# A change to a kernel

A Trainium2 kernel in raw Bass. Each change is traced through the code before it is run; then its result is given, and at the end why.

## The inputs

From the reference program:

~~~python
kernel_name = 'mk_decoder_postln_d1_seqx_r8_066f24'
~~~

The reference program's inputs, by name, type and shape:

~~~text
x: float32 [4, 256, 256]
ctx_512: float32 [4, 256, 64]
L0_attn_w_qkv: float32 [768, 256]
L0_attn_b_qkv: float32 [768]
L0_attn_w_out: float32 [256, 256]
L0_attn_b_out: float32 [256]
L0_xattn_W0: float32 [8, 64, 32]
L0_xattn_a_self0: float32 [8, 32]
L0_xattn_a_neigh0: float32 [8, 32]
L0_xattn_b0: float32 [8, 32]
L0_xattn_W1: float32 [8, 256, 32]
L0_xattn_a_self1: float32 [8, 32]
L0_xattn_a_neigh1: float32 [8, 32]
L0_xattn_b1: float32 [8, 32]
L0_ffn_gate_w: float32 [16, 256]
L0_ffn_expert_gate_w: float32 [16, 176, 256]
L0_ffn_expert_up_w: float32 [16, 176, 256]
L0_ffn_expert_down_w: float32 [16, 256, 176]
L0_ffn_shared_gate_w: float32 [704, 256]
L0_ffn_shared_up_w: float32 [704, 256]
L0_ffn_shared_down_w: float32 [256, 704]
L0_ffn_shared_expert_gate_w: float32 [1, 256]
~~~

## The kernel

This version passes the check below. Parts that the changes do not touch are left out, as marked.

~~~python
import concourse.bass as bass
from concourse import mybir
from contextlib import ExitStack
B, T, D = 4, 256, 256
P = 128
NT = T // P
KD = D // P
NH, DH = 16, 16
# ... lines 9 to 15 stand in the diff
NF = -(-(NE * FE + FS) // P)
NTT = B * NT
# ... lines 18 to 22 left out
CAUSAL = P + T
SMX = 3 * DH + 2
BLOCKS = ((0, 0), (1, 0), (0, 1), (1, 1), (2, 0), (3, 0), (2, 1), (3, 1))
UNITS = 8 * len(BLOCKS)
# ... lines 27 to 47 stand in the diff
    def mark(self, ins):
        ins.then_inc(self.sem, 1)
        self.n += 1
    def wait(self):
        self.eng.wait_ge(self.sem, self.n)
    def link(self, ins):
        self.mark(ins)
        self.wait()
def decoder_layer(nc, xT, x, ctxT, wqkvT, bqkv, woT, bo, W0f, W0r, A0, b0, W1f, W1r, A1, b1,
# ... lines 57 to 61 left out
    AX = mybir.AxisListType
    ctx = ExitStack()
    with ctx:
        def sb(name, shape, dt=f32):
            return ctx.enter_context(nc.sbuf_tensor(name, shape, dt))
        def sem(name):
            return ctx.enter_context(nc.semaphore(name))
        PS = ctx.enter_context(nc.psum_tensor("PS", [P, 8, 512], f32))
# ... lines 70 to 78 left out
        identf = sb("identf", [P, P])
# ... lines 80 to 84 left out
        t2 = sb("t2", [P, NT, 2 * D])
# ... lines 86 to 92 stand in the diff
        negm2 = sb("negm2", [P, NT, 2 * NH], f32r)
        negmT = sb("negmT", [2 * NH, T], f32r)
        pT = sb("pT", [P, PTS, CAUSAL])
        sums = sb("sums", [P, 2, 512])
        orec = sb("orec", [P, NT, NH])
        o_sb = sb("o_sb", [P, NT, D])
# ... lines 99 to 105 stand in the diff
        rstd = sb("rstd", [P, NT])
        mhalf = sb("mhalf", [P, NTT])
# ... lines 108 to 111 left out
        WC = D + 2 * GH
        w0c = sb("w0c", [CF, WC])
        w0h = sb("w0h", [CF, WC], f32r)
        w0l = sb("w0l", [CF, WC], f32r)
# ... lines 116 to 122 stand in the diff
        feat = sb("feat", [P, 2, NT, GH, GO])
        st2 = sb("st2", [P, NT, 4, GH], f32r)
        nsT = sb("nsT", [P, 2, 2 * T], f32r)
        al = sb("al", [P, ALS, 2, T])
        aT = sb("aT", [P, ATS, 4, P])
# ... lines 128 to 137 stand in the diff
        x2T_hi = sb("x2T_hi", [P, KD, B * T], f32r)
        x2T_lo = sb("x2T_lo", [P, KD, B * T], f32r)
        gw_sb = sb("gw_sb", [P, KD, NGP])
        gw_hi = sb("gw_hi", [P, KD, NGP], f32r)
        gw_lo = sb("gw_lo", [P, KD, NGP], f32r)
# ... lines 143 to 151 stand in the diff
        combp = sb("combp", [P, NTT, SLOT], bf16)
        combT = sb("combT", [3 * NG, B * T], bf16)
        WJ = 4 * P + D
# ... lines 155 to 162 left out
        ctx_hi = hid_hi[0:CF, :, :].rearrange("p a c -> p (a c)").rearrange("p (b n) -> p b n", n=T)
# ... lines 164 to 176 stand in the diff
            sc_ps st2_ready stT_ps stT_ready feat_ps feat_ready z_ready z_copied lr_done v_masked
            alpha_ready aT_ps aT_even aT_odd gpv_done gacc_copied gfeat_ps gneg_ready gexp_ready gh_ready ghT_ps ghT_ready
            logit_ps logit_copied logits_turned gate_centered gate_exp comb_ready combT_ps combT_ready
            w_loaded0 w_loaded1 w_split wd_split pool_step g_ready u_ready c_ready silu_done u_used c_used hid_rounded hid_ready
            down_done var3_ready rstd3_ready out_ready out_stored dve_step""".split()
        S = {n: sem(n) for n in names}
# ... lines 183 to 188 left out
        def _(sp):
            def load_x(i, after):
                sp.wait_ge(S["proj_ps"], after)
                sp.dma_start(xT_sb[:], xT[i]).then_inc(S["xT_loaded"], 16)
            def load_residual(i):
                sp.wait_ge(S["y_used"], i)
                sp.dma_start(xres[:], x[i]).then_inc(S["xres_loaded"], 16)
            def place_maxima(i):
                sp.wait_ge(S["negmT_ready"], i + 1)
# ... lines 198 to 204 stand in the diff
                sp.dma_start(gsel[:, slot, :], gate_sel[j]).then_inc(S[f"w_loaded{slot}"], 16)
            sp.dma_start(xT_sb[:], xT[0]).then_inc(S["xT_loaded"], 16)
            for dst, src in ((rope_sb[:], rope_cs), (identf[:], ident), (maskq[:], causal_q)):
                sp.dma_start(dst, src).then_inc(S["tables_loaded"], 16)
            for dst, src in ((stage_n, node_onehot), (reset_sb[:], scan_reset)):
                sp.dma_start(dst, src).then_inc(S["consts_loaded"], 16)
            for b in range(B):
                sp.dma_start(ctx_sb[:, b, :], ctxT[b]).then_inc(S["ctx_loaded"], 16)
            sp.dma_start(xres[:], x[0]).then_inc(S["xres_loaded"], 16)
            for dst, src in ((w1r_sb[:], W1r), (a1_sb[:], A1), (w1c[:, :, 0:D], W1f)):
# ... lines 215 to 222 stand in the diff
            place_maxima(2)
            load_residual(3)
            place_maxima(3)
            sp.wait_ge(S["pv_done"], 4 * B)
# ... lines 227 to 233 left out
            for t in range(NTT):
                sp.wait_ge(S["out_ready"], t + 1)
                sp.dma_start(out[t], y3[:, t, :]).then_inc(S["out_stored"], 16)
            sp.wait_ge(S["out_stored"], 16 * NTT)
        @block.gpsimd
        def _(pool):
            def padding(a):
# ... lines 241 to 246 stand in the diff
            vflat = vaug[:, :, :, :, :].rearrange("p a t h v -> p (a t h) v")
            pool.memset(vflat[:, :, DH:DH + 1], 1.0).then_inc(S["setup_zero"], 1)
            pool.memset(vflat[:, :, DH + 1:VS], 0.0).then_inc(S["setup_zero"], 1)
            pool.wait_ge(S["tables_loaded"], 16 * 3)
            pool.tensor_copy(identb[:], identf[:]).then_inc(S["identb_ready"], 1)
# ... lines 252 to 258 left out
            def split_keys(i, t):
                pool.wait_ge(S["rot_ready"], NT * i + t + 1)
                kv = k3[:, t, :].rearrange("p (h s) -> p h s", s=SLOT)
                src = rot[:, t, NH:2 * NH, :]
                pool.tensor_copy(kv[:, :, 0:DH], src).then_inc(S["k3_hi"], 1)
                pool.tensor_copy(kv[:, :, DH:2 * DH], src)
# ... lines 265 to 270 stand in the diff
                                   ALU.add).then_inc(S["xb_ready"], 1)
            def mask_pair(i, a):
                pool.wait_ge(S["exp_done"], 8 * i + a + 1)
                h = 2 * a % PTS
                blocks = pT[:, h:h + 2, 0:2 * P]
                pool.affine_select(blocks, blocks, [[0, 2], [0, 2], [1, P]], ALU.is_ge, 0.0, base=0,
                                   channel_multiplier=-1).then_inc(S["masked"], 1)
# ... lines 278 to 287 left out
            def split_weights(j, slot, nth, fresh=False):
# ... lines 289 to 291 left out
                split_part(slice(0, 4 * P), j, slot, 1, "w_split", fresh)
                if not fresh:
                    pool.wait_ge(S["down_done"], NCH * (j - 1))
# ... lines 295 to 318 stand in the diff
                if n in EXPS_AT:
                    i, first, end = EXPS_AT[n]
                    for a in range(first, end):
# ... lines 322 to 347 left out
        def _(act):
# ... lines 349 to 355 left out
            act.dma_start(gw_sb[:], gwT).then_inc(S["router_w_loaded"], 16)
            act.wait_ge(S["consts_loaded"], 16 * 2)
            act.wait_ge(S["spread_zero"], 1)
            for t in range(NT):
                act.activation(onehot[0:2 * GH, :, t * P:(t + 1) * P], stage_n, ACT.Copy).then_inc(S["sel_ready"], 1)
# ... lines 361 to 368 stand in the diff
                if a >= 4:
                    act.wait_ge(S["pv_done"], 4 * i + (a - 4) // 2 + 1)
                elif i:
                    act.wait_ge(S["pv_done"], 4 * (i - 1) + 2 + a // 2 + 1)
                base = 0 if i else a % 2 * 4
# ... lines 374 to 381 left out
            def features(b):
                act.wait_ge(S["feat_ps"], b + 1)
                act.activation(feat[:, BLOCKS[b][0] % 2, :, :, :].rearrange("p t h o -> p (t h o)"), PS[:, 3, :],
                               ACT.Copy).then_inc(S["feat_ready"], 1)
            def copy_scores(n):
                act.wait_ge(S["z_ready"], n + 1)
                if n >= ALS:
                    act.wait_ge(S["aT_ps"], n - ALS + 1)
                act.activation(al[:, n % ALS, :, :].rearrange("p r c -> p (r c)"), PS[:, 4 + n % 2, :],
                               ACT.Copy).then_inc(S["z_copied"], 1)
# ... lines 392 to 399 left out
            def turned_alpha(n):
                act.wait_ge(S["aT_ps"], n + 1)
                if n >= ATS:
                    act.wait_ge(S["gpv_done"], (n - ATS) // 4 + 1)
                act.activation(aT[:, n % ATS, :, :], PS[:, 6, :].rearrange("p (a c) -> p a c", c=P),
                               ACT.Copy).then_inc(S["aT_odd"], 1)
# ... lines 406 to 416 left out
            for n in range(8):
                turned_qk(0, n)
            for a in range(8):
# ... lines 420 to 450 stand in the diff
                    attention_out(HEADS_AT[n])
# ... lines 452 to 458 left out
                    feature_sums(n // 8 - 1)
# ... lines 460 to 466 stand in the diff
                act.wait_ge(S["g_ready"], n + 1)
# ... lines 468 to 483 left out
        def _(pe):
# ... lines 485 to 493 left out
            def project_qk(i, t, bank):
                for k in range(KD):
                    mm = pe.matmul(PS[:, bank, :], xT_sb[:, k, t * P:(t + 1) * P], wqkv_sb[:, k, 0:2 * D],
                                   start=(k == 0), stop=(k == KD - 1))
                mm.then_inc(S["proj_ps"], 1)
            def project_v(i, bank):
                for t in range(NT):
                    for k in range(KD):
                        mm = pe.matmul(PS[:, bank, t * D:(t + 1) * D], xT_sb[:, k, t * P:(t + 1) * P],
                                       wqkv_sb[:, k, 2 * D:3 * D], start=(k == 0), stop=(k == KD - 1))
                mm.then_inc(S["proj_ps"], 1)
            def project(i, piece):
# ... lines 506 to 553 stand in the diff
                        mm = pe.matmul(PS[:, base + r, c0:c0 + P], identb[:], maskq[:],
# ... lines 555 to 561 left out
            def scoresT(i, a):
                base = 0 if i else a % 2 * 4
# ... lines 564 to 566 left out
                elif i:
                    pe.wait_ge(S["exp_done"], 8 * i + a)
                elif a >= 2:
# ... lines 570 to 585 stand in the diff
                    pe.wait_ge(S["sums_copied"], 2 * i + 1)
                c0 = q % 2 * T
                for keys in range(NT):
                    for h in range(4 * q, 4 * q + 4):
                        rows = slice(VS * (h % 4), VS * (h % 4 + 1))
# ... lines 591 to 596 left out
            def turn_sums(i):
                pe.wait_ge(S["sums_copied"], 2 * (i + 1))
                pe.wait_ge(S["exp_done"], 8 * (i + 1))
                for t in range(NT):
                    for f in range(NH // 4):
                        c0 = (f % 2) * T + t * P
                        mm = pe.transpose(PS[:, t, f * P:(f + 1) * P], sums[:, f // 2, c0:c0 + P], identf[:])
                mm.then_inc(S["sums_ps"], 1)
            def turn_heads(i):
                pe.wait_ge(S["on_ready"], i + 1)
                for t in range(NT):
                    for k in range(KD):
                        mm = pe.transpose(PS[:, 2, k * T + t * P:k * T + (t + 1) * P],
                                          o_sb[:, t, k * P:(k + 1) * P], identf[:])
                mm.then_inc(S["oT_ps"], 1)
            def output_projection(i):
                pe.wait_ge(S["oT_ready"], i + 1)
                for t in range(NT):
                    for k in range(KD):
                        mm = pe.matmul(PS[:, 0, t * D:(t + 1) * D], oT[:, k, t * P:(t + 1) * P], wo_sb[:, k, :],
                                       start=(k == 0), stop=(k == KD - 1))
                mm.then_inc(S["y_ready"], 1)
# ... lines 619 to 626 left out
            def node_scores(b):
                terms = node_terms(b)
                for t in range(NT):
                    for n, (a, w) in enumerate(terms):
                        mm = pe.matmul(PS[:, 3, t * 2 * GH:(t + 1) * 2 * GH], a(t), w(slice(D, WC)), start=(n == 0),
                                       stop=(n == len(terms) - 1), skip_group_check=True)
                mm.then_inc(S["sc_ps"], 1)
            def turn_node_scores(b):
                pe.wait_ge(S["st2_ready"], b + 1)
                for part in range(2):
                    for t in range(NT):
                        c0 = (1 - part) * T + t * P
                        src = st2[:, t, 2 * part:2 * part + 2, :].bitcast(f32).rearrange("p a h -> p (a h)")
                        mm = pe.transpose(PS[0:2 * GH, 3, c0:c0 + P], src, identf[:])
                mm.then_inc(S["stT_ps"], 1)
# ... lines 642 to 654 left out
            def spread(n):
# ... lines 656 to 662 left out
                par, bank = g % 2, 4 + n % 2
# ... lines 664 to 669 left out
            def turn_alpha(n):
# ... lines 671 to 676 stand in the diff
                mm.then_inc(S["aT_ps"], 1)
            def weigh_features(m):
                b, half = m // 2, m % 2
# ... lines 680 to 686 left out
                first = 4 * m % ATS
                for k in range(NT):
                    for h in range(4):
                        units = aT[:, first + h // 2 * 2:first + h // 2 * 2 + 2, h % 2 * 2 + k, :]
                        mm = pe.matmul(PS[GO * h:GO * (h + 1), 7, half * T:(half + 1) * T].rearrange("p (t c) -> p t c", t=NT),
                                       feat[:, g % 2, k, 4 * half + h, :], units, start=(k == 0), stop=(k == NT - 1),
                                       skip_group_check=True)
                mm.then_inc(S["gpv_done"], 1)
# ... lines 695 to 701 stand in the diff
                    pe.wait_ge(S["feat_ready"], {2: 5, 3: 6, 5: 7, 6: 8}[b])
                for a in range(4):
                    c0 = a % 2 * T + a // 2 * P
                    mm = pe.transpose(PS[:, 3, a * P:(a + 1) * P], gacc[:, c0:c0 + P], identf[:])
                mm.then_inc(S["gfeat_ps"], 1)
            def turn_layer_out(b):
                g, layer = BLOCKS[b]
                pe.wait_ge(S["gh_ready"], b + 1)
                for t in range(NT):
                    for k in range(KD):
                        src = gh[:, t, k * P:(k + 1) * P] if layer == 0 else x2[:, NT * g + t, k * P:(k + 1) * P]
# ... lines 713 to 733 left out
            turn_qk(0)
            for u in range(8):
                scores(0, u)
# ... lines 737 to 785 stand in the diff
                    turn_features(n // 8 - 1)
                if n in PREPARE_AT:
                    b = PREPARE_AT[n]
                    if b == 4:
                        pe.wait_ge(S["feat_ready"], 4)
                    else:
                        pe.wait_ge(S["logit_copied"], 1)
# ... lines 793 to 805 stand in the diff
                if n % 8 == 5 and n >= 13:
# ... lines 807 to 886 left out
        def _(dve):
            chain = Steps(dve, S["dve_step"])
            def fold_weights():
                dve.wait_ge(S["gat_fold_ps"], 1)
# ... lines 891 to 909 stand in the diff
                    dve.tensor_tensor(qk[:, piece, :], PS[:, bank, :], bqkv_sb[:, 0:2 * D], ALU.add).then_inc(S["qk_biased"], 1)
# ... lines 911 to 917 left out
            def rotate(i, t):
# ... lines 919 to 931 left out
                src = rot[:, t, 0:NH, :]
                dve.tensor_copy(qv[:, :, 0:DH], src).then_inc(S["q3_hi"], 1)
                dve.tensor_copy(qv[:, :, 2 * DH:3 * DH], src)
                dve.wait_ge(S["q3_hi"], NT * i + t + 1)
                dve.tensor_tensor(qv[:, :, DH:2 * DH], src, qv[:, :, 0:DH].bitcast(f32),
# ... lines 937 to 943 stand in the diff
            def split_maxima(i):
                dve.wait_ge(S["smax_done"], 8 * (i + 1))
                src = negm[:].rearrange("p t (a r) -> p t r a", r=2)
# ... lines 947 to 985 left out
            def split_scores(b):
                dve.wait_ge(S["sc_ps"], b + 1)
                src = PS[:, 3, 0:NT * 2 * GH].rearrange("p (t w h) -> p t w h", t=NT, h=GH)
                chain.link(dve.tensor_scalar(st2[:, :, 0:4:2, :], src, -1.0, None, ALU.mult))
                for t in range(NT):
                    ins = dve.scalar_tensor_tensor(st2[:, t, 1:4:2, :], src[:, t], -1.0, st2[:, t, 0:4:2, :].bitcast(f32),
                                                   ALU.mult, ALU.subtract)
                ins.then_inc(S["st2_ready"], 1)
# ... lines 994 to 1000 left out
            def leak(n):
                dve.wait_ge(S["z_copied"], n + 1)
                a = al[:, n % ALS, :, :].rearrange("p r c -> p (r c)")
                dve.scalar_tensor_tensor(a, PS[:, 4 + n % 2, :], 0.2, a, ALU.mult, ALU.min).then_inc(S["lr_done"], 1)
# ... lines 1005 to 1013 left out
            def turned_alpha(n):
                dve.wait_ge(S["aT_ps"], n + 1)
                if n >= ATS:
                    dve.wait_ge(S["gpv_done"], (n - ATS) // 4 + 1)
                dve.tensor_copy(aT[:, n % ATS, :, :],
                                PS[:, 6, :].rearrange("p (a c) -> p a c", c=P)).then_inc(S["aT_even"], 1)
# ... lines 1020 to 1028 left out
            def layer_out(b):
                g, layer = BLOCKS[b]
                dve.wait_ge(S["gexp_ready"], b + 1)
                ins = dve.scalar_tensor_tensor(gh[:], gneg[:], -1.0, gy[:], ALU.add, ALU.max)
# ... lines 1033 to 1038 left out
            def turned_layer_out(b):
                g, layer = BLOCKS[b]
                dve.wait_ge(S["ghT_ps"], b + 1)
                src = PS[:, 3, :].rearrange("p (k n) -> p k n", k=KD)
# ... lines 1043 to 1046 left out
                chain.link(dve.tensor_copy(hi, src))
                dve.tensor_tensor(lo, src, hi.bitcast(f32), ALU.subtract).then_inc(S["ghT_ready"], 1)
# ... lines 1049 to 1058 stand in the diff
            split_maxima(0)
# ... lines 1060 to 1083 stand in the diff
                if n % 8 == 4 and n >= 12 and BLOCKS[n // 8 - 1][1]:
# ... lines 1085 to 1090 stand in the diff
                        row_maxima(i, u)
                    if end == 8:
# ... lines 1093 to 1108 stand in the diff
                    turned_layer_out(n // 8 - 1)
# ... lines 1110 to 1123 left out
            r = chain
            dve.wait_ge(S["logits_turned"], 1)
# ... lines 1126 to 1156 stand in the diff
            for part in range(3):
                dst = combp[:, :, part * NG:(part + 1) * NG]
# ... lines 1159 to 1235 left out
    wide = []
# ... lines 1237 to 1248 left out
    half = DH // 2
# ... lines 1250 to 1297 left out
~~~

## The check

Each version is built for the chip and then run in the instruction-level simulator with its race detector on. The run must end, and the outputs must be finite and agree with the reference within bounds. A version can fail by a data race, a semaphore race, a deadlock, NaN or inf, wrong values, a read of memory that it has not written, or a refusal by the build. The simulator fills memory that was never written with NaN and refuses most reads of bytes that still belong to an earlier tile. The race detector takes semaphore waits and drains, with what follows from them, as order. Queue order serves between TensorE's matmuls and transposes, except in the row-tile case below; on another engine it does not order a compute instruction's write after an earlier compute instruction's read, whatever the distance. It also counts as data races, when nothing orders them, two engines on one PSUM bank and 32-partition quadrant, reads included; two matmuls from different row tiles of one tiling mode into one bank and quadrant; and two Pool instructions in which different Q7 cores both read or both write the same 16 partitions, the cores being counted from each operand's start partition. A wait on an engine's compute instruction covers its earlier compute instructions. Most reads of SBUF or PSUM bytes last written under another tensor's name are refused, padding included.

## Change 1, to the kernel above

~~~diff
--- before.py
+++ after.py
@@ -9,7 +9,7 @@
 SLOT = 64
 VS = 32
 CF, GH, GO = 64, 8, 32
-PTS, ALS, ATS = 8, 4, 8
+PTS, ALS, ATS = 8, 5, 8
 NE, FE, FS, TOPK = 16, 176, 704, 4
 NG = NE + 1
 NGP = NG + 1
@@ -27,21 +27,29 @@
 SLOTS = UNITS + 8
 PROJECT_AT = {5: (2, 0), 6: (2, 1), 7: (2, 2), 15: (3, 0), 16: (3, 1), 17: (3, 2)}
 ROTATE_AT = {7: (2, 0), 8: (2, 1), 18: (3, 0), 19: (3, 1)}
-TURN_AT = {0: 1, 9: 2, 26: 3}
-SCORES_AT = {0: (1, 0, 2), 1: (1, 2, 5), 2: (1, 5, 8), 10: (2, 0, 1), 11: (2, 1, 2), 12: (2, 2, 3), 13: (2, 3, 4),
-             14: (2, 4, 5), 15: (2, 5, 6), 16: (2, 6, 8), 27: (3, 0, 1), 28: (3, 1, 2), 29: (3, 2, 3), 30: (3, 3, 4),
-             31: (3, 4, 6), 32: (3, 6, 8)}
-MAXIMA_AT = {3: 1, 17: 2, 33: 3}
-EXPS_AT = {4: (1, 0, 2), 5: (1, 2, 5), 6: (1, 5, 8), 18: (2, 0, 1), 19: (2, 1, 2), 20: (2, 2, 4), 21: (2, 4, 6),
-           22: (2, 6, 8), 34: (3, 0, 2), 35: (3, 2, 4), 36: (3, 4, 6), 37: (3, 6, 8)}
-VALUES_AT = {5: (1, 0, 1), 6: (1, 1, 2), 7: (1, 2, 4), 20: (2, 0, 1), 21: (2, 1, 2), 22: (2, 2, 3), 23: (2, 3, 4),
-             35: (3, 0, 1), 36: (3, 1, 2), 37: (3, 2, 3), 38: (3, 3, 4)}
-SUMS_AT = {6: (1, 0), 7: (1, 1), 21: (2, 0), 23: (2, 1), 36: (3, 0), 38: (3, 1)}
+TURN_AT = {9: 2, 25: 3}
+SCORES_AT = {0: (1, 2, 5), 1: (1, 5, 8), 10: (2, 0, 1), 11: (2, 1, 2), 12: (2, 2, 3), 13: (2, 3, 4), 14: (2, 4, 6),
+             15: (2, 6, 8), 26: (3, 0, 1), 27: (3, 1, 2), 28: (3, 2, 3), 29: (3, 3, 4), 30: (3, 4, 6), 31: (3, 6, 8)}
+MAXIMA_AT = {2: 1, 16: 2, 32: 3}
+EXPS_AT = {3: (1, 0, 2), 4: (1, 2, 4), 5: (1, 4, 6), 6: (1, 6, 8), 17: (2, 0, 1), 18: (2, 1, 2), 19: (2, 2, 3),
+           20: (2, 3, 4), 21: (2, 4, 6), 22: (2, 6, 8), 33: (3, 0, 2), 34: (3, 2, 3), 35: (3, 3, 4), 36: (3, 4, 6),
+           37: (3, 6, 8)}
+VALUES_AT = {4: (1, 0, 1), 5: (1, 1, 2), 6: (1, 2, 3), 7: (1, 3, 4), 19: (2, 0, 1), 21: (2, 1, 2), 22: (2, 2, 3),
+             23: (2, 3, 4), 34: (3, 0, 1), 36: (3, 1, 2), 37: (3, 2, 3), 38: (3, 3, 4)}
+SUMS_AT = {5: (1, 0), 7: (1, 1), 21: (2, 0), 23: (2, 1), 36: (3, 0), 38: (3, 1)}
 HEADS_AT = {7: 1, 24: 2, 38: 3}
 OUT_AT = {7: 1, 25: 2, 39: 3}
 NORM_AT = {7: 1, 26: 2, 39: 3}
 XB_AT = {3: 1, 20: 2, 34: 3}
 PREPARE_AT = {24: 4, 32: 5}
+def score_bank(i, u):
+    if i == 0:
+        return u % 2 * 4
+    return 6 if i == 1 and u in (0, 2, 4) else 0
+def turn_bank(i, n):
+    return (0, 1, 4, 5)[n % 4] if i == 0 else n % 2 + (6 if i == 1 else 0)
+def project_bank(i, piece):
+    return piece if i == 0 else (6, 7, 6)[piece] if i == 1 else 3
 class Steps:
     def __init__(self, eng, sem):
         self.eng, self.sem, self.n = eng, sem, 0
@@ -86,7 +94,7 @@
         rot = qk[:, :, :].rearrange("p t (h d) -> p t h d", d=DH)
         q3 = sb("q3", [P, NT, NH * SLOT], f32r)
         k3 = sb("k3", [P, NT, NH * SLOT], f32r)
-        q3T = sb("q3T", [P, NH // 2, T], f32r)
+        q3T = sb("q3T", [P, 2, NH // 2, T], f32r)
         k3T = sb("k3T", [P, NH // 2, T], f32r)
         vaug = sb("vaug", [P, 2, NT, NH, VS])
         negm = sb("negm", [P, NT, NH])
@@ -99,7 +107,7 @@
         oT = sb("oT", [P, KD, T])
         xb = xres
         resid1 = sb("resid1", [P, NT, D])
-        resid2 = sb("resid2", [P, NT, D])
+        resid2 = resid1
         stats = sb("stats", [P, NT, 6])
         meanvar = sb("meanvar", [P, NT, 2])
         vareps = sb("vareps", [P, NT])
@@ -116,7 +124,6 @@
         w1c = sums[:, :, :].rearrange("p a c -> p (a c)")[:, 0:KD * WC].rearrange("p (k c) -> p k c", k=KD)
         w1h = sb("w1h", [P, KD, WC], f32r)
         w1l = sb("w1l", [P, KD, WC], f32r)
-        b01 = sb("b01", [1, 2, D])
         bh = sb("bh", [1, 2, D], f32r)
         bl = sb("bl", [1, 2, D], f32r)
         mk = sb("mk", [P, 2, NT, T])
@@ -128,10 +135,11 @@
         gmin = sb("gmin", [P, 2, NT * GH])
         gsum = sb("gsum", [P, 2, NT, GH])
         gacc = sb("gacc", [P, 512])
+        b01 = gacc[0:1, :].rearrange("p (l d) -> p l d", l=2)
         gy = sb("gy", [P, NT, D])
         grec = sb("grec", [P, NT, GH])
         gneg = sb("gneg", [P, NT, D])
-        gh = sb("gh", [P, NT, D])
+        gh = gy
         ghT_hi = sb("ghT_hi", [P, KD, T], f32r)
         ghT_lo = sb("ghT_lo", [P, KD, T], f32r)
         x2 = sb("x2", [P, NTT, D])
@@ -143,9 +151,9 @@
         reset_sb = sb("reset_sb", [P, NTT * NE])
         comb = sb("comb", [P, NTT, NG])
         logitsT = qk[0:NGP, :, :].rearrange("p t c -> p (t c)")
-        r_a = sb("r_a", [P, NTT, NE])
-        r_b = sb("r_b", [P, NTT, NE])
-        r_c = sb("r_c", [P, NTT, NE])
+        r_a = o_sb[:, :, :].rearrange("p t d -> p (t d)")[:, 0 * NTT * NE:1 * NTT * NE].rearrange("p (t e) -> p t e", e=NE)
+        r_b = o_sb[:, :, :].rearrange("p t d -> p (t d)")[:, 1 * NTT * NE:2 * NTT * NE].rearrange("p (t e) -> p t e", e=NE)
+        r_c = o_sb[:, :, :].rearrange("p t d -> p (t d)")[:, 2 * NTT * NE:3 * NTT * NE].rearrange("p (t e) -> p t e", e=NE)
         r_s = sb("r_s", [P, NTT])
         r_t = sb("r_t", [P, NTT])
         top8 = sb("top8", [P, NTT, 8])
@@ -164,13 +172,18 @@
         ctx_lo = hid_lo[0:CF, :, :].rearrange("p a c -> p (a c)").rearrange("p (b n) -> p b n", n=T)
         x1 = x2[:, :, :].rearrange("p (b t) d -> p b t d", t=NT)
         w1r_sb = gneg
-        whi = q3T[:, :, :].rearrange("p a b -> p (a b)")[:, 0:2 * WJ].rearrange("p (s w) -> p s w", s=2)
+        def keys_turned(i, half):
+            if i % 2 == 0:
+                return k3T[:, 4 * half:4 * half + 4, :].rearrange("p (k c) n -> p k c n", c=2)
+            over = (x2T_hi, x2T_lo)[half]
+            return over[:, :, 2 * T:4 * T].rearrange("p k (c n) -> p k c n", n=T)
+        whi = q3T[:, :, :, :].rearrange("p i a b -> p (i a b)")[:, 0:2 * WJ].rearrange("p (s w) -> p s w", s=2)
         wlo = k3T[:, :, :].rearrange("p a b -> p (a b)")[:, 0:2 * WJ].rearrange("p (s w) -> p s w", s=2)
         sg, hu, hid = t1, t2, qk
         res3 = q3[:, :, :].bitcast(f32).rearrange("p a (b d) -> p (a b) d", d=D)
         y3 = k3[:, :, :].bitcast(f32).rearrange("p a (b d) -> p (a b) d", d=D)
         names = """tables_loaded consts_loaded wqkv_loaded att_w_loaded gat_w_loaded router_w_loaded xT_loaded xres_loaded ctx_loaded
-            setup_zero spread_zero gat_fold_ps gat_w_ready identb_ready sel_ready ctx_split
+            setup_zero spread_zero gat_fold_ps fold_copied gat_hi gat_w_ready identb_ready sel_ready ctx_split
             proj_ps qk_biased v_ready t2_ready rot_ready q3_hi q3_ready k3_hi k3_ready qkT_ps qkT_ready
             s_ready smax_done negm_ready negmT_ps negmT_ready negT_loaded st_ready exp_done masked pv_done
             sums_copied sums_ps on_ready oT_ps oT_ready xb_ready y_ready y_used var_ready rstd_ready
@@ -198,7 +211,7 @@
                 for odd in range(2):
                     for part in range(2):
                         row, first = SLOT * odd + 3 * DH + part, (2 * odd + part) * (NH // 2)
-                        sp.dma_start(q3T[row:row + 1, :, :].bitcast(f32),
+                        sp.dma_start(q3T[row:row + 1, i % 2, :, :].bitcast(f32),
                                      negmT[first:first + NH // 2, :].bitcast(f32)).then_inc(S["negT_loaded"], 16)
             def load_hidden(j, slot):
                 sp.dma_start(wraw[:, slot, :], ffnW[j]).then_inc(S[f"w_loaded{slot}"], 16)
@@ -215,8 +228,8 @@
                 sp.dma_start(dst, src).then_inc(S["gat_w_loaded"], 16)
             load_x(1, 3)
             place_maxima(0)
+            load_x(2, 6)
             load_residual(1)
-            load_x(2, 6)
             place_maxima(1)
             load_residual(2)
             load_x(3, 9)
@@ -241,6 +254,7 @@
                 return a[:, :, :].bitcast(f32).rearrange("p t (h s) -> p t h s", s=SLOT)
             pool.memset(mhalf[:], -0.5).then_inc(S["setup_zero"], 1)
             pool.memset(onehot[:].bitcast(f32), 0.0).then_inc(S["spread_zero"], 1)
+            pool.memset(nsT[:].bitcast(f32), 0.0).then_inc(S["spread_zero"], 1)
             pool.memset(padding(q3)[:, :, :, 3 * DH:SLOT], 0.0).then_inc(S["setup_zero"], 1)
             pool.memset(padding(k3)[:, :, :, 3 * DH:SMX], 1.0).then_inc(S["setup_zero"], 1)
             pool.memset(padding(k3)[:, :, :, SMX:SLOT], 0.0).then_inc(S["setup_zero"], 1)
@@ -265,6 +279,19 @@
                 pool.wait_ge(S["k3_hi"], NT * i + t + 1)
                 pool.tensor_tensor(kv[:, :, 2 * DH:3 * DH], src, kv[:, :, 0:DH].bitcast(f32),
                                    ALU.subtract).then_inc(S["k3_ready"], 1)
+            def split_graph_weights():
+                pool.wait_ge(S["fold_copied"], 1)
+                pool.wait_ge(S["gat_w_loaded"], 16 * 8)
+                pool.wait_ge(S["router_w_loaded"], 16)
+                pool.tensor_copy(w0h[:], w0c[:]).then_inc(S["gat_hi"], 1)
+                pool.tensor_copy(w1h[:], w1c[:]).then_inc(S["gat_hi"], 1)
+                pool.tensor_copy(bh[:], b01).then_inc(S["gat_hi"], 1)
+                pool.tensor_copy(gw_hi[:], gw_sb[:]).then_inc(S["gat_hi"], 1)
+                pool.wait_ge(S["gat_hi"], 4)
+                pool.tensor_tensor(w0l[:], w0c[:], w0h[:].bitcast(f32), ALU.subtract)
+                pool.tensor_tensor(bl[:], b01, bh[:].bitcast(f32), ALU.subtract)
+                pool.tensor_tensor(gw_lo[:], gw_sb[:], gw_hi[:].bitcast(f32), ALU.subtract)
+                pool.tensor_tensor(w1l[:], w1c[:], w1h[:].bitcast(f32), ALU.subtract).then_inc(S["gat_w_ready"], 1)
             def add_output_bias(i):
                 pool.wait_ge(S["xres_loaded"], 16 * (i + 1))
                 pool.tensor_tensor(xb[:], xres[:], bo_sb[:].unsqueeze(1).broadcast_to([P, NT, D]),
@@ -295,24 +322,24 @@
                 split_part(slice(4 * P, WJ), j, slot, 2, "wd_split", fresh)
             sines(0, 0)
             sines(0, 1)
-            pool.memset(nsT[:].bitcast(f32), 0.0).then_inc(S["spread_zero"], 1)
             split_keys(0, 0)
             split_keys(0, 1)
             pool.wait_ge(S["ctx_loaded"], 16 * B)
             pool.tensor_copy(ctx_hi, ctx_sb).then_inc(S["ctx_split"], 1)
             pool.wait_ge(S["ctx_split"], 1)
             pool.tensor_tensor(ctx_lo, ctx_sb, ctx_hi.bitcast(f32), ALU.subtract).then_inc(S["ctx_split"], 1)
+            split_graph_weights()
             pool.wait_ge(S["att_w_loaded"], 48)
             add_output_bias(0)
-            pool.memset(combp[:], 0.0).then_inc(S["setup_zero"], 1)
             sines(1, 0)
             sines(1, 1)
-            for a in range(4):
+            pool.memset(combp[:], 0.0).then_inc(S["setup_zero"], 1)
+            for a in range(6):
                 mask_pair(0, a)
             split_keys(1, 0)
+            for a in range(6, 8):
+                mask_pair(0, a)
             split_keys(1, 1)
-            for a in range(4, 8):
-                mask_pair(0, a)
             inverse_deviation(0)
             normed = 1
             for n in range(SLOTS):
@@ -361,8 +388,12 @@
             def turned_qk(i, n):
                 act.wait_ge(S["qkT_ps"], 8 * i + n + 1)
                 t, half, which = n // 4, n % 2, (n % 4) // 2
-                act.activation((q3T, k3T)[which][:, 4 * half:4 * half + 4, t * P:(t + 1) * P],
-                               PS[:, n % (2 if i else 4), :].rearrange("p (a c) -> p a c", c=P),
+                cols = slice(t * P, (t + 1) * P)
+                if which == 0:
+                    dst = q3T[:, i % 2, 4 * half:4 * half + 4, cols].rearrange("p (k c) n -> p k c n", c=2)
+                else:
+                    dst = keys_turned(i, half)[:, :, :, cols]
+                act.activation(dst, PS[:, turn_bank(i, n), :].rearrange("p (k c n) -> p k c n", c=2, n=P),
                                ACT.Copy).then_inc(S["qkT_ready"], 1)
             def numerators(i, a):
                 act.wait_ge(S["st_ready"], 8 * i + a + 1)
@@ -420,31 +451,39 @@
                 numerators(0, a)
                 if a == 3:
                     features(0)
-                if a == 5:
+                if a == 6:
                     attention_sums(0, 0)
-                if a == 6:
-                    features(1)
             attention_sums(0, 1)
+            features(1)
+            copy_scores(0)
+            copy_scores(1)
+            for n in range(4):
+                turned_qk(1, n)
+            for n in range(4, 6):
+                turned_qk(1, n)
             attention_out(0)
-            copy_scores(0)
+            for n in range(6, 8):
+                turned_qk(1, n)
             for n in range(SLOTS):
-                if n + 1 < UNITS:
-                    copy_scores(n + 1)
+                if n % 2 == 0 and 0 < n <= UNITS:
+                    turned_alpha(n - 1)
                 if n in TURN_AT:
                     for piece in range(8):
                         turned_qk(TURN_AT[n], piece)
                 if n in EXPS_AT:
                     i, first, end = EXPS_AT[n]
-                    for a in range(first, end):
-                        numerators(i, a)
+                    numerators(i, first)
                 if n % 8 == 3 and n >= 11:
                     elu_exp(n // 8 - 1)
                 if n in SUMS_AT and SUMS_AT[n][1]:
                     attention_sums(*SUMS_AT[n])
                 if n < UNITS:
                     exps(n)
-                if n % 2 == 0 and 0 < n <= UNITS:
-                    turned_alpha(n - 1)
+                if n + 2 < UNITS:
+                    copy_scores(n + 2)
+                if n in EXPS_AT:
+                    for a in range(first + 1, end):
+                        numerators(i, a)
                 if n in SUMS_AT and not SUMS_AT[n][1]:
                     attention_sums(*SUMS_AT[n])
                 if n in HEADS_AT:
@@ -460,7 +499,7 @@
                 if n - 1 in PREPARE_AT:
                     features(PREPARE_AT[n - 1])
             act.wait_ge(S["gate_centered"], 1)
-            act.activation(r_b[:], r_a[:], ACT.Exp).then_inc(S["gate_exp"], 1)
+            act.activation(r_b, r_a, ACT.Exp).then_inc(S["gate_exp"], 1)
             act.activation(r_t[:], PS[:, 7, 0:NTT * NGP].rearrange("p (t g) -> p t g", g=NGP)[:, :, NE],
                            ACT.Exp, scale=-1.0).then_inc(S["gate_exp"], 1)
             def silu(n, c):
@@ -506,48 +545,57 @@
                 if piece == 0:
                     pe.wait_ge(S["xT_loaded"], 16 * (i + 1))
                     if i == 1:
-                        pe.wait_ge(S["qkT_ready"], 8)
+                        pe.wait_ge(S["fold_copied"], 1)
                     else:
                         pe.wait_ge(S["feat_ready"], i)
-                    project_qk(i, 0, 3)
-                elif piece == 1:
+                elif piece == 1 and i > 1:
                     pe.wait_ge(S["qk_biased"], NT * i + 1)
-                    project_qk(i, 1, 3)
+                elif piece == 2:
+                    pe.wait_ge(S["qk_biased"], NT * i + (1 if i == 1 else 2))
+                if piece < 2:
+                    project_qk(i, piece, project_bank(i, piece))
                 else:
-                    pe.wait_ge(S["qk_biased"], NT * i + 2)
-                    project_v(i, 3)
-            def turn_qk(i):
+                    project_v(i, project_bank(i, piece))
+            def turn_qk(i, first=0, end=8):
                 deep = 2 if i else 4
-                for n in range(8):
+                for n in range(first, end):
                     t, half, which = n // 4, n % 2, (n % 4) // 2
                     if half == 0:
                         pe.wait_ge(S[("q3_ready", "k3_ready")[which]], NT * i + t + 1)
                     if n >= deep:
                         pe.wait_ge(S["qkT_ready"], 8 * i + n - deep + 1)
+                    elif n == 0 and i == 1:
+                        pe.wait_ge(S["v_ready"], 2)
                     elif n == 0 and i:
                         pe.wait_ge(S["y_used"], i)
                     elif n == 0:
-                        pe.wait_ge(S["v_ready"], 1)
+                        pe.wait_ge(S["qk_biased"], 2)
                     src = (q3, k3)[which]
                     for a in range(4):
                         c0 = (4 * half + a) * P
-                        mm = pe.transpose(PS[:, n % deep, a * P:(a + 1) * P], src[:, t, c0:c0 + P].bitcast(f32), identf[:])
+                        mm = pe.transpose(PS[:, turn_bank(i, n), a * P:(a + 1) * P], src[:, t, c0:c0 + P].bitcast(f32), identf[:])
                     mm.then_inc(S["qkT_ps"], 1)
             def scores(i, u):
-                base = 0 if i else u % 2 * 4
+                base = score_bank(i, u)
                 if u == 0:
                     pe.wait_ge(S["qkT_ready"], 8 * (i + 1))
+                elif i == 1 and u == 1:
+                    pe.wait_ge(S["y_used"], 1)
+                elif i == 1 and u < 5:
+                    pe.wait_ge(S["smax_done"], 8 + u - 1)
+                elif i == 1 and u == 5:
+                    pe.wait_ge(S["smax_done"], 8 + 4)
                 elif i:
                     pe.wait_ge(S["smax_done"], 8 * i + u)
                 elif u >= 2:
                     pe.wait_ge(S["smax_done"], u - 1)
                 for r in range(2):
                     rows = slice(SLOT * r, SLOT * (r + 1))
-                    pe.matmul(PS[:, base + r, 0:P], q3T[rows, u, 0:P], k3T[rows, u, 0:P],
+                    pe.matmul(PS[:, base + r, 0:P], q3T[rows, i % 2, u, 0:P], keys_turned(i, u // 4)[rows, u % 4 // 2, u % 2, 0:P],
                               start=True, stop=False, skip_group_check=True)
                 for r in range(2):
                     rows = slice(SLOT * r, SLOT * (r + 1))
-                    pe.matmul(PS[:, base + r, P:CAUSAL], q3T[rows, u, P:T], k3T[rows, u, :],
+                    pe.matmul(PS[:, base + r, P:CAUSAL], q3T[rows, i % 2, u, P:T], keys_turned(i, u // 4)[rows, u % 4 // 2, u % 2, :],
                               start=False, stop=False, skip_group_check=True)
                 for r in range(2):
                     for c0 in (0, T):
@@ -570,16 +618,18 @@
                     pe.wait_ge(S["exp_done"], a - 1)
                 for r in range(2):
                     rows = slice(SLOT * r, SLOT * (r + 1))
-                    pe.matmul(PS[:, base + r, 0:CAUSAL].rearrange("p (c q) -> p c q", q=P)[:, 0:3:2, :], k3T[rows, a, 0:P],
-                              q3T[rows, a, :].rearrange("p (c q) -> p c q", q=P), start=True, stop=False,
+                    pe.matmul(PS[:, base + r, 0:CAUSAL].rearrange("p (c q) -> p c q", q=P)[:, 0:3:2, :], keys_turned(i, a // 4)[rows, a % 4 // 2, a % 2, 0:P],
+                              q3T[rows, i % 2, a, :].rearrange("p (c q) -> p c q", q=P), start=True, stop=False,
                               skip_group_check=True)
                 for r in range(2):
                     rows = slice(SLOT * r, SLOT * (r + 1))
-                    mm = pe.matmul(PS[:, base + r, P:T], k3T[rows, a, P:T], q3T[rows, a, P:T], start=False, stop=True,
+                    mm = pe.matmul(PS[:, base + r, P:T], keys_turned(i, a // 4)[rows, a % 4 // 2, a % 2, P:T], q3T[rows, i % 2, a, P:T], start=False, stop=True,
                                    skip_group_check=True)
                 mm.then_inc(S["st_ready"], 1)
             def weigh_values(i, q):
                 pe.wait_ge(S["masked"], 8 * i + 2 * q + 2)
+                if q == 0:
+                    pe.wait_ge(S["v_ready"], i + 1)
                 if q == 0 and i:
                     pe.wait_ge(S["oT_ready"], i)
                 if q == 2:
@@ -671,6 +721,8 @@
                 pe.wait_ge(S["alpha_ready"], n + 1)
                 if n:
                     pe.wait_ge(S[("aT_even", "aT_odd")[(n - 1) % 2]], (n - 1) // 2 + 1)
+                else:
+                    pe.wait_ge(S["smax_done"], 8 + 5)
                 for a in range(4):
                     m = a % 2
                     mm = pe.transpose(PS[:, 6, a * P:(a + 1) * P], al[:, n % ALS, a // 2, m * P:(m + 1) * P], identf[:])
@@ -695,7 +747,7 @@
             def turn_features(b):
                 pe.wait_ge(S["gacc_copied"], b + 1)
                 if b < 2:
-                    pe.wait_ge(S["v_ready"], b + 3)
+                    pe.wait_ge(S["v_ready"], 3)
                 elif b in (4, 7):
                     pe.wait_ge(S["logit_copied"], 2 if b == 4 else 3)
                 else:
@@ -737,49 +789,57 @@
             project(1, 0)
             turn_maxima(0)
             project(1, 1)
-            for a in range(8):
-                scoresT(0, a)
-                if a == 0:
-                    project(1, 2)
-                if a == 1:
-                    pe.wait_ge(S["gat_w_ready"], 1)
-                    pe.wait_ge(S["sel_ready"], 2)
-                    pe.wait_ge(S["ctx_split"], 2)
-                    pe.wait_ge(S["v_ready"], 2)
-                    node_scores(0)
-                if a == 2:
-                    turn_node_scores(0)
-                if a == 3:
-                    node_features(0)
-                    weigh_values(0, 0)
-                if a == 4:
-                    pe.wait_ge(S["feat_ready"], 1)
-                    node_scores(1)
-                if a == 5:
-                    turn_node_scores(1)
-                    weigh_values(0, 1)
-                if a == 6:
-                    node_features(1)
+            pe.wait_ge(S["gat_w_ready"], 1)
+            pe.wait_ge(S["ctx_split"], 2)
+            node_scores(0)
+            project(1, 2)
+            turn_node_scores(0)
+            scoresT(0, 0)
+            scoresT(0, 1)
+            pe.wait_ge(S["sel_ready"], 2)
+            node_features(0)
+            scoresT(0, 2)
+            scoresT(0, 3)
+            weigh_values(0, 0)
+            scoresT(0, 4)
+            scoresT(0, 5)
+            weigh_values(0, 1)
+            pe.wait_ge(S["feat_ready"], 1)
+            node_scores(1)
+            scoresT(0, 6)
+            scoresT(0, 7)
             weigh_values(0, 2)
+            turn_node_scores(1)
             weigh_values(0, 3)
-            turn_sums(0)
-            turn_heads(0)
-            output_projection(0)
+            node_features(1)
             spread(0)
             spread(1)
+            turn_qk(1, 0, 4)
+            turn_sums(0)
+            turn_qk(1, 4, 6)
+            turn_heads(0)
+            turn_qk(1, 6, 8)
+            output_projection(0)
+            scores(1, 0)
+            scores(1, 1)
             for n in range(SLOTS):
+                if 0 < n <= UNITS:
+                    turn_alpha(n - 1)
+                if n in EXPS_AT:
+                    i, first, end = EXPS_AT[n]
+                    scoresT(i, first)
+                if n in VALUES_AT:
+                    j, q0, q1 = VALUES_AT[n]
+                    for q in range(q0, q1):
+                        weigh_values(j, q)
                 if n + 2 < UNITS:
                     spread(n + 2)
-                if n in VALUES_AT:
-                    i, first, end = VALUES_AT[n]
-                    for q in range(first, end):
-                        weigh_values(i, q)
                 if n in TURN_AT:
                     turn_qk(TURN_AT[n])
                 if n in SCORES_AT:
-                    i, first, end = SCORES_AT[n]
-                    for u in range(first, end):
-                        scores(i, u)
+                    j, u0, u1 = SCORES_AT[n]
+                    for u in range(u0, u1):
+                        scores(j, u)
                 if n in MAXIMA_AT:
                     turn_maxima(MAXIMA_AT[n])
                 if n % 8 == 2 and n >= 10:
@@ -793,13 +853,10 @@
                     node_scores(b)
                 if n - 1 in PREPARE_AT:
                     turn_node_scores(PREPARE_AT[n - 1])
-                if 0 < n <= UNITS:
-                    turn_alpha(n - 1)
                 if n % 4 == 1 and 5 <= n <= UNITS + 1:
                     weigh_features((n - 5) // 4)
                 if n in EXPS_AT:
-                    i, first, end = EXPS_AT[n]
-                    for a in range(first, end):
+                    for a in range(first + 1, end):
                         scoresT(i, a)
                 if n % 8 == 4 and n >= 12:
                     turn_layer_out(n // 8 - 1)
@@ -891,19 +948,10 @@
                 chain.mark(dve.tensor_copy(w0c[:, D:WC], PS[0:CF, 6, 0:2 * GH]))
                 chain.mark(dve.tensor_copy(w1c[:, :, D:WC], PS[:, 7, 0:KD * 2 * GH].rearrange("p (k c) -> p k c", k=KD)))
                 chain.wait()
-                chain.mark(dve.tensor_copy(w0h[:], w0c[:]))
-                chain.mark(dve.tensor_copy(w1h[:], w1c[:]))
-                chain.mark(dve.tensor_copy(bh[:], b01[:]))
-                dve.wait_ge(S["router_w_loaded"], 16)
-                chain.mark(dve.tensor_copy(gw_hi[:], gw_sb[:]))
-                chain.wait()
-                dve.tensor_tensor(bl[:], b01[:], bh[:].bitcast(f32), ALU.subtract)
-                dve.tensor_tensor(w0l[:], w0c[:], w0h[:].bitcast(f32), ALU.subtract)
-                dve.tensor_tensor(gw_lo[:], gw_sb[:], gw_hi[:].bitcast(f32), ALU.subtract)
-                dve.tensor_tensor(w1l[:], w1c[:], w1h[:].bitcast(f32), ALU.subtract).then_inc(S["gat_w_ready"], 1)
+                dve.tensor_copy(gmin[:, 0, 0:1], mhalf[:, 0:1]).then_inc(S["fold_copied"], 1)
             def add_bias(i, piece):
                 dve.wait_ge(S["proj_ps"], 3 * i + piece + 1)
-                bank = 3 if i else piece
+                bank = project_bank(i, piece)
                 if piece < 2:
                     if i:
                         dve.wait_ge(S["k3_ready"], NT * (i - 1) + piece + 1)
@@ -937,7 +985,7 @@
                                   ALU.subtract).then_inc(S["q3_ready"], 1)
             def row_maxima(i, u):
                 dve.wait_ge(S["s_ready"], 8 * i + u + 1)
-                b = 0 if i else u % 2 * 4
+                b = score_bank(i, u)
                 dve.tensor_reduce(negm[:, 0, 2 * u:2 * u + 2], PS[:, b:b + 2, 0:P], AX.X, ALU.max, negate=True)
                 dve.tensor_reduce(negm[:, 1, 2 * u:2 * u + 2], PS[:, b:b + 2, P:CAUSAL], AX.X, ALU.max,
                                   negate=True).then_inc(S["smax_done"], 1)
@@ -1049,10 +1097,11 @@
             dve.wait_ge(S["setup_zero"], 6)
             dve.wait_ge(S["att_w_loaded"], 48)
             dve.wait_ge(S["tables_loaded"], 16 * 3)
-            for piece in range(3):
-                add_bias(0, piece)
+            add_bias(0, 0)
             rotate(0, 0)
+            add_bias(0, 1)
             rotate(0, 1)
+            add_bias(0, 2)
             fold_weights()
             for u in range(8):
                 row_maxima(0, u)
@@ -1060,24 +1109,29 @@
             add_bias(1, 0)
             turned_maxima(0)
             add_bias(1, 1)
+            split_scores(0)
             add_bias(1, 2)
-            split_scores(0)
             turned_scores(0)
+            rotate(1, 0)
+            rotate(1, 1)
             split_scores(1)
             turned_scores(1)
-            rotate(1, 0)
-            rotate(1, 1)
             attention_over_sums(0)
             first_residual(0)
             dve.wait_ge(S["consts_loaded"], 16 * 2)
             dve.wait_ge(S["sel_ready"], 2)
             dve.wait_ge(S["ctx_split"], 2)
+            leak(0)
             mask(0, 0)
-            leak(0)
+            row_maxima(1, 0)
             count = 1
             for n in range(SLOTS):
                 if n < UNITS:
                     mask_and_min(n)
+                if n + 1 < UNITS:
+                    leak(n + 1)
+                if n == 0:
+                    row_maxima(1, 1)
                 if n in NORM_AT and OUT_AT.get(n) != NORM_AT[n]:
                     mask(NORM_AT[n], count)
                     count += 1
@@ -1085,6 +1139,8 @@
                     g = BLOCKS[n // 8 - 1][0]
                     normed(count, resid2, x2[:, NT * g:NT * (g + 1), :]).then_inc(S["gh_ready"], 1)
                     count += 1
+                if n % 2 and 0 < n <= UNITS:
+                    turned_alpha(n - 1)
                 if n in SCORES_AT:
                     i, first, end = SCORES_AT[n]
                     for u in range(first, end):
@@ -1093,16 +1149,12 @@
                         split_maxima(i)
                 if n in MAXIMA_AT:
                     turned_maxima(MAXIMA_AT[n])
-                if n + 1 < UNITS:
-                    leak(n + 1)
                 if n % 8 == 2 and n >= 10:
                     divide(n // 8 - 1)
                 if n in PREPARE_AT:
                     split_scores(PREPARE_AT[n])
                 if n - 1 in PREPARE_AT:
                     turned_scores(PREPARE_AT[n - 1])
-                if n % 2 and 0 < n <= UNITS:
-                    turned_alpha(n - 1)
                 if n % 8 == 3 and n >= 11:
                     layer_out(n // 8 - 1)
                 if n % 8 == 4 and n >= 12:
@@ -1126,31 +1178,31 @@
             routed = PS[:, 7, 0:NTT * NGP].rearrange("p (t g) -> p t g", g=NGP)[:, :, 0:NE]
             r.link(dve.tensor_reduce(r_s[:], routed, AX.X, ALU.max))
             wide = lambda a: a.unsqueeze(2).broadcast_to([P, NTT, NE])
-            dve.tensor_tensor(r_a[:], routed, wide(r_s[:]), ALU.subtract).then_inc(S["gate_centered"], 1)
+            dve.tensor_tensor(r_a, routed, wide(r_s[:]), ALU.subtract).then_inc(S["gate_centered"], 1)
             dve.wait_ge(S["gate_exp"], 2)
-            r.link(dve.tensor_reduce(r_s[:], r_b[:], AX.X, ALU.add))
+            r.link(dve.tensor_reduce(r_s[:], r_b, AX.X, ALU.add))
             r.link(dve.reciprocal(r_s[:], r_s[:]))
-            r.link(dve.tensor_tensor(r_a[:], r_b[:], wide(r_s[:]), ALU.mult))
+            r.link(dve.tensor_tensor(r_a, r_b, wide(r_s[:]), ALU.mult))
             for t in range(NTT):
                 ins = dve.max(top8[:, t, :], r_a[:, t, :])
             r.link(ins)
             fourth = top8[:, :, TOPK - 1]
-            r.mark(dve.tensor_tensor(r_b[:], r_a[:], wide(fourth), ALU.is_gt))
-            r.mark(dve.tensor_tensor(r_c[:], r_a[:], wide(fourth), ALU.is_equal))
+            r.mark(dve.tensor_tensor(r_b, r_a, wide(fourth), ALU.is_gt))
+            r.mark(dve.tensor_tensor(r_c, r_a, wide(fourth), ALU.is_equal))
             r.wait()
-            r.link(dve.tensor_reduce(r_s[:], r_b[:], AX.X, ALU.add))
+            r.link(dve.tensor_reduce(r_s[:], r_b, AX.X, ALU.add))
             r.link(dve.tensor_scalar(r_s[:], r_s[:], -1.0, float(TOPK), ALU.mult, ALU.add))
             rank = comb[:].rearrange("p t g -> p (t g)")[:, 0:NTT * NE]
-            r.link(dve.tensor_tensor_scan(rank, reset_sb[:], r_c[:].rearrange("p t g -> p (t g)"), 0.0,
+            r.link(dve.tensor_tensor_scan(rank, reset_sb[:], r_c.rearrange("p t g -> p (t g)"), 0.0,
                                           ALU.mult, ALU.add))
             rank3 = rank.rearrange("p (t g) -> p t g", g=NE)
             r.link(dve.tensor_tensor(rank3, rank3, wide(r_s[:]), ALU.is_le))
-            r.link(dve.tensor_tensor(r_c[:], r_c[:], rank3, ALU.mult))
-            r.link(dve.tensor_tensor(r_b[:], r_b[:], r_c[:], ALU.add))
-            r.link(dve.tensor_tensor(r_b[:], r_b[:], r_a[:], ALU.mult))
-            r.link(dve.tensor_reduce(r_s[:], r_b[:], AX.X, ALU.add))
+            r.link(dve.tensor_tensor(r_c, r_c, rank3, ALU.mult))
+            r.link(dve.tensor_tensor(r_b, r_b, r_c, ALU.add))
+            r.link(dve.tensor_tensor(r_b, r_b, r_a, ALU.mult))
+            r.link(dve.tensor_reduce(r_s[:], r_b, AX.X, ALU.add))
             r.link(dve.reciprocal(r_s[:], r_s[:]))
-            r.mark(dve.tensor_tensor(comb[:, :, 0:NE], r_b[:], wide(r_s[:]), ALU.mult))
+            r.mark(dve.tensor_tensor(comb[:, :, 0:NE], r_b, wide(r_s[:]), ALU.mult))
             r.link(dve.tensor_scalar(r_t[:], r_t[:], 1.0, None, ALU.add))
             r.link(dve.reciprocal(comb[:, :, NE], r_t[:]))
             dve.wait_ge(S["setup_zero"], 7)
~~~

### Trace

1. The hunks in order.
 - Constants: `ALS` 4→5.
 - Slot tables shift. `TURN_AT` loses batch 1 and moves batch 3 to slot 25. `PROJECT_AT` is untouched. `score_bank`, `turn_bank` and `project_bank` are new.
 - `q3T` gains a parity dimension.
 - Aliases: `resid2 = resid1`, `b01` in `gacc`, `gh = gy`, and `r_a/r_b/r_c` in `o_sb`.
 - `keys_turned` puts odd batches in `x2T_hi/lo[:, :, 2T:4T]`. Semaphores `fold_copied` and `gat_hi` are new.
 - SP: `load_x(2, 6)` moves earlier.
 - Pool: the `nsT` memset moves, and `split_graph_weights` takes over the DVE splitting.
 - ACT: copies and slot order change, and batch 1 is turned before the slots.
 - PE: project, turn and score waits change. `v_ready` is added in `weigh_values`, `smax_done` 13 in `turn_alpha(0)`, and `turn_features` now waits `v_ready` 3. The prologue and slot order change.
 - DVE: fold, prologue, slot order and router views change.

2. Space. `q3T` adds 8*256*4 = 8192 bytes per partition and `al` adds 2048. Removed are `resid2` 2048, `b01` 2048, `gh` 2048 and the three `r_` tiles 1536, which makes 7680. Growth is 2560 bytes. The total cannot be formed because declarations are left out.

3. Shapes. For odd batches `over[:, :, 2T:4T]` is [128,2,512] and becomes [128,2,2,256]. Head pair u reads `u//4`, `u%4//2`, `u%2`, and the even view splits 4 pairs the same way. ACT writes [128,2,2,128] from 512 PSUM columns. `r_*` need 384 of the 512 columns of `o_sb`. `b01` needs 512 columns of `gacc`. `whi` needs 1536 columns, which fit in parity 0 of `q3T`. These close.

4. Does `x2T` still hold keys when block outputs arrive? Blocks 2 and 3 fill graphs 0 and 1, the first 2T columns. Graphs 2 and 3 come from blocks 6 and 7, from slot 60 on. The keys of batch 3 are last read at slot 37. Names and dtype agree. Closed.

5. Prologue banks. `project(1, 0)` writes bank 6 after `fold_copied`, which follows `chain.wait()` on both fold copies, so bank 7 is free too. `project(1, 2)` returns to bank 6 after `qk_biased` 3, the value of `add_bias(1, 0)`. `turn_qk(1)` uses banks 6 and 7 after `v_ready` 2, which also covers the read of bank 7. `turn_qk(0)` uses 0, 1, 4, 5 after `qk_biased` 2, which frees 0 and 1; bank 2 is not touched by it. Closed.

6. `spread(0)` now precedes `turn_sums(0)`, which carried `exp_done` 8. Are banks 4 and 5 free? `weigh_values(0, 3)` waits `masked` 8, and `mask_pair(0, 7)` waits `exp_done` 8. Closed by that chain.

7. Scores of batch 1. u=0,2,4 use banks 6/7 and the rest 0/1. u=2 waits 9 (u=0 read), u=3 waits 10, u=4 waits 11, u=5 waits 12 (u=3 read), u=6 waits 14 and u=7 waits 15. u=1 waits `y_used` 1. `turn_alpha(0)` waits 13, which is u=4 read. Closed.

8. Pool split. `fold_copied` needs DVE `rotate(0, 1)`, whose Pool inputs `sines(0, *)` precede it. Four `gat_hi` increments match the wait of 4. `w1c` lies in `sums`, and ACT overwrites it only after `pv_done`, issued by PE after `gat_w_ready`. `gacc` follows the same chain for `b01`. The added DVE copy reads `mhalf`, covered by `setup_zero` 6. The count 16*8 on `gat_w_loaded` rests partly on omitted lines.

9. Aliases. `layer_out` writes `gh` over `gy` element by element. PE reads it, and DVE waits `ghT_ps` in `turned_layer_out` before the next `divide`. `resid1` is normed at 26, `resid2` is written at 27 and normed at 28. The `gneg_ready`/`gexp_ready` round trip orders the write of 27 after the read of 26. Closed.

10. Score ring. `copy_scores(n)` for n=5 waits `aT_ps` 1, which is unit 0 turned in al slot 0. ACT slot n copies n+2, and DVE slot n leaks n+1, copied in ACT slot n-1. PE turns n-1 at the start of slot n, and DVE or ACT drain it later. No cycle appears.

11. `TURN_AT` 25: `turn_qk(3)` waits `y_used` 3, supplied by DVE slot 25 from `output_projection(2)`. The PE place of that projection in the slots is left out, so a cycle is possible but not shown.

12. `turn_features`. It writes all of bank 3. Before, b=1 waited `v_ready` 4; now `if b < 2: pe.wait_ge(S["v_ready"], 3)`. `PROJECT_AT[17] = (3, 2)` with `project_bank(3, 2)` = 3, so the values of batch 3 are written into bank 3 at slot 17 and read by DVE in `add_bias(3, 2)`, the producer of `v_ready` 4. `turn_features(1)` runs at slot 18. For b=0 at slot 10, value 3 matches `PROJECT_AT[7]`; for b=1 it is one projection too old.

13. Does something else order that DVE read before the transposes?
 - `turn_alpha(17)` needs alpha 17 and `aT_even` for unit 16. The latter is DVE slot 17 work, and the place of `add_bias` in that slot is not printed.
 - `spread(20)` reuses the bank of unit 18, whose leak is in DVE slot 17, near the top.
 - `scoresT(2, 1)` needs `numerators(2, 0)`, ACT slot 17.
 - `gacc_copied` 2 comes from ACT `feature_sums(1)`. In slot 18 after `exps(18)`, it could inherit DVE slot 18 through the mask. In slot 17 it inherits only DVE slot 17's start. Its condition is left out. `weigh_features(3)` finishes its block at slot 17, so slot 17 is the natural place.

14. If unordered, PE writes bank 3 while DVE may still read the same bank and quadrants. The Trainium skill's PSUM page says a TensorE write with a VectorE read on one bank and quadrant is a collision, not arbitrated. The detector counts it even when timing separates them.

15. Weighing. Most new accesses close. The dropped `v_ready` 4 removes the only printed direct order between the batch 3 value projection's reader and the next writer of bank 3. Indirect cover depends on an omitted line. Ranked behind it are the slot 25 turn as a deadlock and the unseen SBUF total. The forecast is a PSUM race at `turn_features(1)`, with real doubt.

Verdict before the run: it fails with a data race (chance of passing: 43 in 100).

### Result

The version failed with a data race.

~~~text
PsumBankConflict: PSUM bank conflict (core 0): DVE READ(PS) and the earlier PE WRITE(PS) both use PSUM bank 3, partitions 0-31, and nothing orders them: the earlier instruction is PE instruction #751 and engine DVE is only synchronized with PE instructions through #736.
Prior Instruction I-2130 :  PE Matmult out=[dt.float32@PS_set+1920:[[4096, 128], [1, 128]]] in=[dt.float32@identf_set:[[128, 128], [1, 128]], dt.float32@gacc_set+384:[[512, 128], [1, 128]]] start_tensor_calc=True stop_tensor_calc=True is_transpose=True tile_size=(128, 128) tile_position=(0, 0)  update:S[gfeat_ps]++1
Current Instruction I-3953 : DVE TensorTensor wait:S[pv_done]>=8 out=[dt.float32@vaug_set+1024:[[2048, 128], [32, 32], [1, 16]]] in=[dt.float32@PS_set+1536:[[4096, 128], [1, 512]], dt.float32@bqkv_sb_set+512:[[768, 128], [0, 2], [1, 256]]] op=AluOpType.add  update:S[v_ready]++1
~~~

## Trying a fix

Step 12 found it. PE #751, `gacc` offset 384 into `PS` 1920, is the last transpose of `turn_features(1)`; the DVE read waiting `pv_done` 8 is `add_bias(3, 2)`. DVE is synchronized only through #736. The fixed `v_ready` 3 is the fault; `b + 3` must return.

~~~diff
--- before.py
+++ after.py
@@ -748,5 +748,5 @@
                 pe.wait_ge(S["gacc_copied"], b + 1)
                 if b < 2:
-                    pe.wait_ge(S["v_ready"], 3)
+                    pe.wait_ge(S["v_ready"], b + 3)
                 elif b in (4, 7):
                     pe.wait_ge(S["logit_copied"], 2 if b == 4 else 3)
~~~

Block 0 keeps `v_ready` 3 and block 1 again waits for 4, so its transposes follow the read by `add_bias(3, 2)`. That read was not synchronized with the transposes, so it likely stands ahead of `divide(1)` and the wait closes no cycle. The risk that remains is hidden: `turn_qk(3)` at slot 25 waits `y_used` 3, and `OUT_AT` puts the output of batch 2 in that same slot, so a deadlock may follow. Chance of passing: 66 in 100.

The patched version deadlocked.

~~~text
DeadlockException: Deadlock detected!
simulate(): machine quiescent with 45 timeline(s) still parked — deadlock:
  core 0 I-2347: parked on DeviceAcquire { device: Engine { engine: PE, component: WAIT_STAGE }, role: OTHER, parts: DeviceParts { mask: 65535, mode: 0 } }
  core 0 I-2347: parked on SemWait { wait: SyncWait { sync_type: semaphore, id: 146, ant_name: Some("y_used"), wait_mode: sem_ge_imm, wait_value: Some(3), wait_reg: None }, receive_overhead_ns: 29 }
  core 0 I-2348: parked on DeviceAcquire { device: Engine { engine: PE, component: WAIT_STAGE }, role: OTHER, parts: DeviceParts { mask: 65535, mode: 0 } }
  core 0 I-2349: parked on DeviceAcquire { device: Engine { engine: PE, component: WAIT_STAGE }, role: OTHER, parts: DeviceParts { mask: 65535, mode: 0 } }
[cut]
~~~

### A second try, on top of the first

The first fault is gone, and one that it hid now shows. PE instruction I-2347 is parked on `y_used` 3. In printed code only `turn_qk(3)` asks for that value: its `n == 0` branch waits `y_used`, i. The change moved it with `TURN_AT` from slot 26 to 25. `y_used` 3 says that DVE has read the output of batch 2 from bank 0, and `OUT_AT` issues `output_projection(2)` in slot 25. Its call is left out, but it likely stands below the `TURN_AT` block, so PE waits on its own later matmuls. The wait guards bank 0 and must stay. A repair can turn batch 3 after slot 25. Slot 26 serves, since `TURN_AT` precedes `SCORES_AT` within a slot. Batch 2 turns at 9, after its output at 7.

~~~diff
--- before.py
+++ after.py
@@ -28,5 +28,5 @@
 PROJECT_AT = {5: (2, 0), 6: (2, 1), 7: (2, 2), 15: (3, 0), 16: (3, 1), 17: (3, 2)}
 ROTATE_AT = {7: (2, 0), 8: (2, 1), 18: (3, 0), 19: (3, 1)}
-TURN_AT = {9: 2, 25: 3}
+TURN_AT = {9: 2, 26: 3}
 SCORES_AT = {0: (1, 2, 5), 1: (1, 5, 8), 10: (2, 0, 1), 11: (2, 1, 2), 12: (2, 2, 3), 13: (2, 3, 4), 14: (2, 4, 6),
              15: (2, 6, 8), 26: (3, 0, 1), 27: (3, 1, 2), 28: (3, 2, 3), 29: (3, 3, 4), 30: (3, 4, 6), 31: (3, 6, 8)}
~~~

PE issues `output_projection(2)` in slot 25 before it waits for `y_used` 3 in slot 26. ACT turns batch 3 ahead of `exps(26)`, and `scores(3, 0)` follows in the same PE slot behind `qkT_ready` 32; DVE asks for those scores only after its mask and leak. No cycle appears in the printed order. The risk is a wait in an omitted part of slot 26, or a later race in the routing or the feed-forward part that was never reached. Chance of passing: 70 in 100.

The patched version passed the check.

The pass confirms both patches together; slot 26 without the repaired wait was not run, and the patched version was not run on a chip. They cure both faults, giving up only the turn of batch 3 one slot early. The second cause says that "only `turn_qk(3)` asks for that value"; on PE that holds, but SP's `load_residual(3)` also waits for `y_used` 3. Its sentence "Batch 2 turns at 9, after its output at 7" names the wrong batch: `OUT_AT` gives slot 7 to the output of batch 1, which is the one whose `y_used` 2 the turn of batch 2 needs; the output of batch 2 is in slot 25. The place of `output_projection(2)` was guessed from left-out lines.

## Why change 1 failed

The deciding rule of the race, in the message and the stated check, is that two engines on one PSUM bank and quadrant need an order, reads included. Before the change `b + 3` made block 1 wait for batch 3's values to be read from bank 3.

The deadlock has another rule: an engine runs its stream in order, so PE cannot pass a wait whose increment depends on its own later matmuls. Slot 26 protected batch 3's turn before, one slot after its `OUT_AT` entry for batch 2.

The missing `v_ready` order could harm a chip too: the Trainium skill's PSUM page makes an overlapping access an unarbitrated collision, and a late read would get transposed features. Not run on a chip.

The trace in hindsight. The forecast was right. Step 12 decided it: the wait is one projection too old at slot 18, on bank 3. Step 13 looked for indirect cover and rested on left-out lines, the place of `add_bias` in DVE's slot 17 and the condition around `feature_sums`; the message settles that no such cover exists. Step 14 pictured PE writing during the read, while the simulator met the write first, which is the same missing order. Step 11's doubt about `turn_qk(3)` at slot 25 was borne out: with the race cured, the first try deadlocked on `y_used` 3. The pass of the patched version, whose buffers are the same, settles step 2's space doubt for the build.

To carry over. When a wait before a PSUM bank is rewritten changes from an index-dependent count to a constant, work out for each index which reader of that bank came last and whether the constant reaches its increment. When a slot table moves a wait earlier, check that the same engine has by then issued the work which that wait needs.
